# A change to a kernel

A Trainium2 kernel in raw Bass. Each change is traced through the code before it is run; then its result is given, and at the end why.

## The inputs

From the reference program:

~~~python
kernel_name = 'mk_flamingo_gated_d1_seqx_r4_0a0707'
~~~

The reference program's inputs, by name, type and shape:

~~~text
x: float32 [4, 1024, 256]
ctx_768: float32 [4, 154, 192]
mask_BxS2_bk0: bool [4, 154]
g_xattn: float32 [1]
g_ffn: float32 [1]
L0_xattn_W_q: float32 [256, 512]
L0_xattn_W_k: float32 [192, 512]
L0_xattn_W_v: float32 [192, 512]
L0_xattn_W_o: float32 [512, 256]
L0_xattn_b_o: float32 [256]
L0_ffn_gate_w: float32 [32, 256]
L0_ffn_e_bias: float32 [32]
L0_ffn_up_w: float32 [32, 128, 256]
L0_ffn_down_w: float32 [32, 256, 128]
L0_ffn_shared_up_w: float32 [512, 256]
L0_ffn_shared_down_w: float32 [256, 512]
~~~

## The kernel

This version passes the check below. Parts that the changes do not touch are left out, as marked.

~~~python
from contextlib import ExitStack
import concourse.bass as bass
from concourse import mybir
F32 = mybir.dt.float32
BF16 = mybir.dt.bfloat16
I32 = mybir.dt.int32
U32 = mybir.dt.uint32
U8 = mybir.dt.uint8
ALU = mybir.AluOpType
ACT = mybir.ActivationFunctionType
AX_X = mybir.AxisListType.X
P = 128
EPS = 1e-5
BIG = 3.0e38
RSQRT_MAGIC = 1597463007.0
ROUTED_SCALE = 2.5
N_TOK, D = 4096, 256
NB, J = 4, 154
NH, DH, INNER = 8, 64, 512
KC, MC = D // P, INNER // P
NE, NG, GE, TOPG, TOPK = 32, 8, 4, 4, 6
NT = N_TOK // P
TB = 4
# ... lines 24 to 47 stand in the diff
DONE = [-(-((TOPK * P * t + NE * (P - 1)) // P) // 2) for t in SEG_END[:-1]]
# ... lines 49 to 52 left out
def flamingo_block(nc, x, ctx_t, mask, g_xattn, g_ffn, w_q, w_k, w_v, w_o, b_o, gate_t, e_bias,
# ... lines 54 to 59 left out
    with ExitStack() as ctx:
        def sb(name, shape, dt):
            return ctx.enter_context(nc.sbuf_tensor(name, shape, dt))
        def sem(name):
# ... lines 64 to 73 stand in the diff
        gate_w = sb("gate_w", [P, KC, NE], F32)
        cst = sb("cst", [P, C_ALL], F32)
        ident = cst[:, C_EYE:C_EYE + P]
# ... lines 77 to 87 left out
        ones_bf = sb("ones_bf", [P, P], BF16)
        pad_row = sb("pad_row", [P, ROW], F32)
        st1 = sb("st1", [P, 4, 6], F32)
        mv1 = sb("mv1", [P, NT, 2], F32)
# ... lines 92 to 97 stand in the diff
        x1t = sb("x1t", [P, KC, P], F32)
        x_n2 = sb("x_n2", [P, 8, ROW], F32)
        mid = sb("mid", [P, 12 * ROW + 2 * 1024], F32)
# ... lines 101 to 112 stand in the diff
        h_t = att[:, 1536:2048].rearrange("p (r n) -> p r n", r=2)
        x2t = [a.rearrange("p (c n) -> p c n", c=KC) for a in (
            hid_0[:, 0:1024], hid_0[:, 1024:2048], mid[:, 0:1024], mid[:, 1024:2048], mid[:, 2048:3072],
            mid[:, 12 * ROW:12 * ROW + 1024], mid[:, 12 * ROW + 1024:12 * ROW + 2048], att[:, 2560:3584])]
# ... lines 117 to 123 stand in the diff
        rsum = sb("rsum", [P, 2, NH], F32)
# ... lines 125 to 133 left out
        hot_g = sb("hot_g", [P, TB, TOPG, NG], F32)
# ... lines 135 to 142 stand in the diff
        run_d = sb("run_d", [P, NE], F32)
# ... lines 144 to 165 left out
        exp_i = sb("exp_i", [1, N_TILES], I32)
# ... lines 167 to 175 stand in the diff
        s_wq = sem("query_output_weights_loaded")
        s_const = sem("constants_loaded")
        s_mrow = sem("mask_row_loaded")
        s_sh = sem("shared_weights_loaded")
        s_we = [sem(f"expert_weights_loaded_{i}") for i in range(3)]
# ... lines 181 to 187 stand in the diff
        s_ma = sem("map_saved_by_act")
        s_mv = sem("map_saved_by_dve")
# ... lines 190 to 196 stand in the diff
        s_pn = sem("prob_ready")
        s_ptp = sem("prob_t_psum")
        s_pt = sem("prob_t")
        s_av = sem("attn_out_psum")
        s_x1 = sem("residual_ready")
        s_xn2 = sem("normed_2")
        s_x2p = sem("normed_2_t_psum")
        s_x2t = sem("normed_2_t")
# ... lines 205 to 207 left out
        s_dn = sem("shared_out_psum")
# ... lines 209 to 222 stand in the diff
        s_pst = sem("tile_compare_ready")
# ... lines 224 to 239 left out
        s_pl2 = [sem(f"late_parts_loaded_{i}") for i in range(N_LAST)]
# ... lines 241 to 273 stand in the diff
        for g, (kind, b, n) in enumerate(groups):
            first_of.setdefault((kind, b), g)
            last_of[kind, b] = g
        def saved(eng, g):
            return (g + 2) // 2 if eng == 0 else (g + 1) // 2
        @block.sync
        def _(sp):
# ... lines 281 to 290 left out
            for i, (a, b, tiles) in enumerate(((0, EARLY_1, 16), (EARLY_1, EARLY_2, 24), (EARLY_2, NE, 32))):
                sp.wait_ge(s_av, tiles)
                sp.dma_start(w_exp[:, a:b, :], w_moe[:, a:b, :]).then_inc(s_we[i], 16)
            sp.wait_ge(s_end, 1)
            regs = [[sp.alloc_register(f"sp_row_{i}_{j}") for j in range(4)] for i in range(4)]
            for q in range(NE // 4):
                sp.load(regs[q % 4], end_i[0:1, 4 * q:4 * q + 4])
# ... lines 298 to 305 stand in the diff
            def load_rows(p):
# ... lines 307 to 311 left out
                for j in range(2):
                    at = sp.snap(regs[p // 2 % 4][p % 2 * 2 + j], min_val=0, max_val=DUMMY + NE * P)
# ... lines 314 to 324 left out
            for i in range(N_LAST):
                sp.dma_start(sums[:, i, :, :].rearrange("p k d -> p (k d)"), part_tiles[NT - N_LAST + i]).then_inc(s_pl2[i], 16)
            for t in range(PART_LOAD[100], NT - N_LAST):
                store(t)
            sp.wait_ge(s_st, 16 * NT)
# ... lines 330 to 356 stand in the diff
                b = t // TB
                pool.wait_ge(s_slot, b + 1)
# ... lines 359 to 368 stand in the diff
                pool.wait_ge(s_ey[p % 2], p // 2 + 1)
# ... lines 370 to 374 left out
        def _(act):
            A = nc.scalar
            act.dma_start(gates[:, 0:1], g_xattn.partition_broadcast(P)).then_inc(s_const, 16)
            act.dma_start(gates[:, 1:2], g_ffn.partition_broadcast(P)).then_inc(s_const, 16)
            act.dma_start(cst[:], consts).then_inc(s_const, 16)
# ... lines 380 to 421 stand in the diff
                    act.wait_ge(s_av, T)
                n = 256 if g == 2 else 512
                A.activation(prob_t[:, 512 * g:512 * g + n], ps[:, 3 + g % 2, 0:n], ACT.Copy).then_inc(s_pt, 1)
# ... lines 425 to 431 stand in the diff
                A.activation(h, h, ACT.Square).then_inc(s_h, 1)
# ... lines 433 to 442 left out
            def save_x2t(b, j):
                act.wait_ge(s_x2p, 2 * b + j + 1)
                if b == NBLK - 1:
                    act.wait_ge(s_av, NT)
                A.activation(x2t[b][:, :, 256 * j:256 * j + 256].rearrange("p c (t n) -> p c t n", t=2),
                             ps[:, 5 - j, :].rearrange("p (t c n) -> p c t n", t=2, c=KC), ACT.Copy).then_inc(s_x2t, 1)
            def logits_exp(b):
                act.wait_ge(s_lg, b + 1)
# ... lines 451 to 472 stand in the diff
# ... lines 473 to 491 left out
            def save_out(p):
# ... lines 493 to 496 left out
                for j in range(2):
                    ins = A.activation(y_sb[:, p % 4, j * D:(j + 1) * D], ps[:, 6, j * D:(j + 1) * D], ACT.Copy,
                                       scale=pair_w[:, p // 2 % 4, j, 0:1])
                ins.then_inc(s_ey[0], 1)
            def load_parts(t):
                if t in (0, *SEG_END):
                    done = DONE[(0, *SEG_END).index(t)]
# ... lines 504 to 524 left out
            for t in range(NT - N_LAST, NT):
                act.wait_ge(s_fin, t + 1)
                act.dma_start(out_tiles[t], x_all[:, t, :]).then_inc(s_st, 16)
# ... lines 528 to 537 stand in the diff
# ... lines 538 to 549 left out
# ... lines 550 to 597 stand in the diff
                V.tensor_reduce(nmax[:, T % 2, h:h + n], ps[:, q, 0:n * J].rearrange("p (a j) -> p a j", a=n),
                                op=ALU.max, axis=AX_X, negate=True).then_inc(s_max, 1)
            def invert(T):
                dve.wait_ge(s_exp, 3 * T + 3)
                V.reciprocal(rsum[:, T % 2, :], esum[:, T % 2, :]).then_inc(s_rs, 1)
            def residual(T):
                dve.wait_ge(s_av, T + 1)
                V.tensor_tensor(x_all[:, T, :], ps[:, 7, 0:D], x_all[:, T, :], ALU.add).then_inc(s_x1, 1)
                dve.drain()
                V.bn_stats(st2[:], x_all[:, T, :])
                dve.drain()
                V.bn_aggr(mv2[:, T % (2 * TB), :], st2[:])
            def norm_out(b):
# ... lines 611 to 619 stand in the diff
                                    ALU.subtract, ALU.mult).then_inc(s_xn2, 1)
            def add_shared(i, h):
                dve.wait_ge(s_dn, 2 * i + h + 1)
# ... lines 623 to 629 left out
            def router_groups(b):
# ... lines 631 to 700 left out
            def rank_taken(b):
                dve.wait_ge(s_rk, b + 1)
                V.tensor_tensor(slot_e[:], ps[:, 5, 0:P].rearrange("p (t e) -> p t e", t=TB),
                                base_e.unsqueeze(1).broadcast_to([P, TB, NE]), ALU.add).then_inc(s_rkr, 1)
            def router_slots(b):
                V.tensor_reduce(run_d[:], sel[:].rearrange("p t e -> p e t"), op=ALU.add, axis=AX_X)
                dve.drain()
                V.tensor_tensor(live, live, run_d[:], ALU.add)
                V.tensor_tensor(picked[:], hot[:], slot_e[:].unsqueeze(2).broadcast_to([P, TB, TOPK, NE]), ALU.mult)
                dve.drain()
                if TB * (b + 1) in SEG_END[:-1]:
                    seg = SEG_END.index(TB * (b + 1)) + 1
                    V.tensor_copy(run[:, seg * NE:(seg + 1) * NE], live)
# ... lines 714 to 726 stand in the diff
                    norm_in(T + 2)
# ... lines 728 to 746 stand in the diff
            router_slots(6)
# ... lines 748 to 844 left out
            for t in range(NT - N_LAST, NT):
# ... lines 846 to 852 left out
                V.tensor_tensor(x_all[:, t, :], ps[:, t % 4, 0:D], x_all[:, t, :], ALU.add).then_inc(s_fin, 1)
        @block.tensor
        def _(pe):
# ... lines 856 to 888 stand in the diff
                    for c in (2 * n, 2 * n + 1):
                        pairs = [m for m, ch in AV if ch == c]
                        for m in pairs:
                            at = P + c * P - 2 * m * J
# ... lines 893 to 936 stand in the diff
                    if c % 4 == 0:
                        pe.wait_ge(s_pt, 3 * T + c // 4 + 1)
                    ins = M(ps[:, 7, 0:D], prob_t[:, c * P:(c + 1) * P], maps_u[b][:, c, :], start=c == 0, stop=c == NCH - 1)
                ins.then_inc(s_av, 1)
            def normed_2_t(b, j):
                pe.wait_ge(s_xn2, TB * b + 2 * j + 2)
                if j == 1:
                    pe.wait_ge(s_pt, 3 * min(TB * b + 6, NT))
                elif b >= 1:
                    pe.wait_ge(s_rkr, b)
                for i in range(2):
                    T = TB * b + 2 * j + i
                    for c in range(KC):
                        ins = nc.tensor.transpose(ps[:, 5 - j, i * 256 + c * P:i * 256 + (c + 1) * P],
                                                  normed(T)[:, c * P:(c + 1) * P], ident)
                ins.then_inc(s_x2p, 1)
            def logits(b):
                pe.wait_ge(s_x2t, 2 * b + 2)
                for i in range(TB):
                    for c in range(KC):
                        ins = M(ps[:, 5, i * NE:(i + 1) * NE], x2t[b][:, c, i * P:(i + 1) * P], gate_w[:, c, :],
                                start=c == 0, stop=c == KC - 1, skip_group_check=True)
                ins.then_inc(s_lg, 1)
            def ranks(b):
                pe.wait_ge(s_sel, b + 1)
                if b >= 1:
                    pe.wait_ge(s_slot, b)
                o = ps[:, 5, 0:P].rearrange("p (t e) -> p t e", t=TB)
                M(o, tri_bf[:], sel[:], start=True, stop=False, skip_group_check=True)
                M(o, ones_bf[:], live.unsqueeze(1).broadcast_to([P, TB, NE]), start=False, stop=False, skip_group_check=True)
                for i in range(TB - 1):
                    ins = M(o[:, i + 1:TB, :], ones_bf[:], sel[:, i:i + 1, :].broadcast_to([P, TB - 1 - i, NE]),
                            start=False, stop=i == TB - 2, skip_group_check=True)
                ins.then_inc(s_rk, 1)
# ... lines 971 to 980 stand in the diff
                    ins = M(ps[:, s, :], up_sh[:, c, s, :], x2t[i][:, c, :], start=c == 0, stop=c == KC - 1)
                ins.then_inc(s_up, 1)
            def down(i):
# ... lines 984 to 990 stand in the diff
# ... lines 991 to 993 left out
                    ins.then_inc(s_dn, 1)
# ... lines 995 to 1001 left out
            def down_late(t):
                if t % TB == 0:
                    pe.wait_ge(s_h, t + TB)
                if t > TB * GAP:
                    pe.wait_ge(s_acc2, t - TB * GAP)
                for s in range(4):
# ... lines 1008 to 1032 stand in the diff
            normed_2_t(7, 1)
# ... lines 1034 to 1053 left out
            M(ps[:, 5, 256:256 + N_TILES], exp_m[:], inside, start=True, stop=True, skip_group_check=True).then_inc(s_tab, 1)
            for s in range(4):
                up(4, s)
            down(3)
# ... lines 1058 to 1064 stand in the diff
            regs = [[pe.alloc_register(f"pe_exp_{i}_{j}") for j in range(4)] for i in range(2)]
# ... lines 1066 to 1133 left out
def kernel(x, ctx_768, mask_BxS2_bk0, g_xattn, g_ffn, L0_xattn_W_q, L0_xattn_W_k, L0_xattn_W_v, L0_xattn_W_o,
# ... lines 1135 to 1140 left out
    shape = x.shape
    f32 = np.float32
    def by_rows(a, chunks):
        a = np.asarray(a, f32)
# ... lines 1145 to 1150 stand in the diff
    sup = np.asarray(L0_ffn_shared_up_w).reshape(4, P, KC, P).transpose(3, 2, 0, 1).reshape(P, -1)
# ... lines 1152 to 1163 left out
    arrays = {
        "x": x.reshape(-1, D),
# ... lines 1166 to 1172 stand in the diff
        "w_sh": np.concatenate([sup, sdn], axis=1),
# ... lines 1174 to 1186 left out
~~~

## The check

Each version is built for the chip and then run in the instruction-level simulator with its race detector on. The run must end, and the outputs must be finite and agree with the reference within bounds. A version can fail by a data race, a semaphore race, a deadlock, NaN or inf, wrong values, a read of memory that it has not written, or a refusal by the build. The simulator fills memory that was never written with NaN and refuses most reads of bytes that still belong to an earlier tile.

## Change 1, to the kernel above

~~~diff
--- before.py
+++ after.py
@@ -24,24 +24,28 @@
 NBLK = NT // TB
 HJ = NH * J
 NCH = -(-HJ // P)
-BANK_H = (3, 3, 2)
-BANK_0 = (0, 3, 6)
-MAP_HEADS = ([(0, 0), (2, 0), (4, 0)], [(1, 0), (3, 0), (5, 0)], [(6, 0), (6, 1)], [(7, 0), (7, 1)],
-             [(0, 1), (2, 1), (4, 1)], [(1, 1), (3, 1), (5, 1)])
+BANK_H = (3, 2, 3)
+BANK_0 = (0, 3, 5)
+HALVES = ((0, 5), (1, 6), (2, 4), (3, 7))
 REGION = N_TOK + P
 N_TILES = 224
 N_PAIRS = N_TILES // 2
 DUMMY = NE * REGION
 WIN = P + 2 * J + P
-MAP_A, MAP_U = KC * HJ, NCH * D
-MAP = MAP_A + MAP_U
-EARLY_1 = 19
+U_SIZE, K_SIZE = NCH * D, MC * NB * J
+K_AT = NB * U_SIZE
+Q_AT = K_AT + K_SIZE
+PROB_AT = Q_AT + MC * P
+TAIL = NE * 512
+RING_BANKS = (0, 1, 2, 3, 4, 5, 7)
+FIRST_Q = 31
+EARLY_1 = 10
 AV = [(m, c) for m in range(MC) for c in range(NCH) if c * P < (2 * m + 2) * J and (c + 1) * P > 2 * m * J]
 C_EYE, C_IOTA, C_BASE, C_TRI, C_CUM, C_TILE, C_EXP, C_SEG, C_PAD, C_DST = 0, 128, 160, 192, 320, 448, 672, 673, 674, 675
 C_ALL = C_DST + TB * TOPK
 R_ID, R_W, R_TO, R_BASE, ROW = D, D + TOPK, D + 2 * TOPK, D + 3 * TOPK, D + 3 * TOPK + 2
-EARLY_2 = 29
-GAP = 6
+EARLY_2 = 15
+GAP = 7
 NSEG = 4
 ROW_0 = DUMMY - TOPK * N_TOK
 SEG_END = (12, 20, 28, NT)
@@ -64,10 +68,11 @@
             return ctx.enter_context(nc.semaphore(name))
         ps = ctx.enter_context(nc.psum_tensor("ps", [P, 8, 512], F32))
         x_all = sb("x_all", [P, NT, D], F32)
-        big = sb("big", [P, NB * MAP], F32)
-        maps_a = [big[:, b * MAP:b * MAP + MAP_A].rearrange("p (c n) -> p c n", c=KC) for b in range(NB)]
-        maps_u = [big[:, b * MAP + MAP_A:(b + 1) * MAP].rearrange("p (c n) -> p c n", c=NCH) for b in range(NB)]
-        w_exp = big[:, 0:NE * 512].rearrange("p (e n) -> p e n", e=NE)
+        big = sb("big", [P, TAIL + 4 * TB * P + TB * ROW + 560], F32)
+        maps_u = [big[:, b * U_SIZE:(b + 1) * U_SIZE].rearrange("p (c n) -> p c n", c=NCH) for b in range(NB)]
+        k_all = big[:, K_AT:Q_AT].rearrange("p (m n) -> p m n", m=MC)
+        q_t = big[:, Q_AT:PROB_AT].rearrange("p (m n) -> p m n", m=MC)
+        w_exp = big[:, 0:TAIL].rearrange("p (e n) -> p e n", e=NE)
         w_shared = sb("w_shared", [P, 2048], F32)
         up_sh = w_shared[:, 0:1024].rearrange("p (c s n) -> p c s n", c=KC, s=4)
         down_sh = w_shared[:, 1024:2048].rearrange("p (s n) -> p s n", s=4)
@@ -92,6 +97,7 @@
         rstd1 = sb("rstd1", [P, NT], F32)
         nwt = sb("nwt", [P, 3, NT], F32)
         st2 = sb("st2", [P, 6], F32)
+        mask_bf = sb("mask_bf", [P, NB, J], BF16)
         mv2 = sb("mv2", [P, 2 * TB, 2], F32)
         rstd2 = sb("rstd2", [P, TB], F32)
         x_n1 = sb("x_n1", [P, 2, D], F32)
@@ -101,12 +107,12 @@
         ring = mid[:, 0:12 * ROW].rearrange("p (r j d) -> p r j d", r=6, j=2)
         hid = sb("hid", [P, 2, 4, TB * P], F32)
         h_late = hid[:, 1, :, :]
-        h_odd = big[:, NE * 512:NE * 512 + 4 * TB * P].rearrange("p (s n) -> p s n", s=4)
-        h_shared = [h_late, h_odd] * 3 + [h_late] * 2
-        x_n2b = big[:, NE * 512 + 4 * TB * P:NE * 512 + 4 * TB * P + TB * ROW].rearrange("p (t d) -> p t d", t=TB)
+        h_odd = big[:, TAIL:TAIL + 4 * TB * P].rearrange("p (s n) -> p s n", s=4)
+        h_shared = [h_late, h_odd] * 3 + [h_late, h_late]
+        x_n2b = big[:, TAIL + 4 * TB * P:TAIL + 4 * TB * P + TB * ROW].rearrange("p (t d) -> p t d", t=TB)
         hid_0 = hid[:, 0, :, :].rearrange("p s n -> p (s n)")
         att = sb("att", [P, 3 * NCH * P], F32)
-        prob = att[:, 0:2 * NCH * P].rearrange("p (r n) -> p r n", r=2)
+        prob = [att[:, 0:NCH * P], att[:, NCH * P:2 * NCH * P], big[:, PROB_AT:PROB_AT + NCH * P]]
         prob_t = att[:, 2 * NCH * P:3 * NCH * P]
         xt = att[:, 0:1024].rearrange("p (r n) -> p r n", r=2)
         h_tok = att[:, 1024:1536].rearrange("p (r n) -> p r n", r=2)
@@ -117,7 +123,7 @@
         y_sb = hid[:, 0, :, :]
         sums = big[:, 0:N_LAST * TOPK * D].rearrange("p (r k d) -> p r k d", r=N_LAST, k=TOPK)
         parts_sb = [a.rearrange("p (k d) -> p k d", k=TOPK) for a in (
-            big[:, NE * 512:NE * 512 + TOPK * D], big[:, NE * 512 + TOPK * D:NE * 512 + 2 * TOPK * D],
+            big[:, TAIL:TAIL + TOPK * D], big[:, TAIL + TOPK * D:TAIL + 2 * TOPK * D],
             x_n2[:, :, :].rearrange("p t d -> p (t d)")[:, 0:TOPK * D])]
         nmax = sb("nmax", [P, 2, NH], F32)
         esum = sb("esum", [P, 2, NH], F32)
@@ -135,8 +141,7 @@
         masked = sb("masked", [P, TB, NE], F32)
         hot = sb("hot", [P, TB, TOPK, NE], F32)
         picked = sb("picked", [P, TB, TOPK, NE], F32)
-        mask_f = hot[0:1, :, :, :].rearrange("p t k e -> p (t k e)")[:, 0:NB * J].rearrange("p (b j) -> p b j", b=NB)
-        mask_u8 = picked[0:1, :, :, :].rearrange("p t k e -> p (t k e)")[:, 0:NB * J // 4].bitcast(U8).rearrange("p (b j) -> p b j", b=NB)
+        mask_u8 = picked[:, :, :, :].rearrange("p t k e -> p (t k e)")[:, 0:NB * J // 4].bitcast(U8)
         sel = sb("sel", [P, TB, NE], BF16)
         run = sb("run", [P, (NSEG + 1) * NE], BF16)
         live = run[:, NSEG * NE:(NSEG + 1) * NE]
@@ -167,9 +172,8 @@
         end_i = sb("end_i", [1, NE], I32)
         flat = hid[:, :, :, :].rearrange("p a s n -> p (a s n)")
         wk, wv, wq, wo = [flat[:, i * 1024:(i + 1) * 1024].rearrange("p (c n) -> p c n", c=n)
-                          for i, n in enumerate((2, 2, MC, MC))]
+                          for i, n in enumerate((2, 2, KC, MC))]
         ctx_s = prob_t[:, 0:2 * NB * J].rearrange("p (c n) -> p c n", c=2)
-        k_pad = prob[:, :, 0:HJ].rearrange("p b (h j) -> p b h j", h=NH)
         v_pad = mid[:, 0:2 * MC * WIN].rearrange("p (b m w) -> p b m w", b=2, m=MC)
         s_x = [sem(f"x_loaded_{i}") for i in range(4)]
         s_wk = sem("key_value_weights_loaded")
@@ -181,7 +185,6 @@
         s_clr = sem("buffers_cleared")
         s_ready = sem("constants_ready")
         s_tanh = sem("tanh_ready")
-        s_wqc = sem("query_weights_centred")
         s_mask = sem("mask_row_ready")
         s_mfix = sem("maps_completed")
         s_mp = sem("map_psum")
@@ -190,7 +193,10 @@
         s_xn1 = sem("normed_1")
         s_x1p = sem("normed_1_t_psum")
         s_x1t = sem("normed_1_t")
+        s_qp = sem("queries_psum")
+        s_q = sem("queries")
         s_sc = sem("scores_psum")
+        s_half = sem("bank_1_writes_of_row_half")
         s_max = sem("max_ready")
         s_exp = sem("exp_ready")
         s_rs = sem("sum_inverted")
@@ -209,14 +215,13 @@
         s_acc = sem("shared_added")
         s_dn2 = sem("late_shared_out_psum")
         s_acc2 = sem("late_shared_added")
-        s_spare = sem("spare_rows_cleared")
         s_lg = sem("logits_psum")
         s_le = sem("logits_exp")
         s_sel = sem("selection_ready")
         s_rk = sem("rank_psum")
         s_rkr = sem("rank_taken")
         s_slot = sem("slots_ready")
-        s_sca = [sem(f"rows_scattered_{i}") for i in range(2)]
+        s_sca = [sem(f"rows_scattered_{i}") for i in range(3)]
         s_cnt = sem("counts_psum")
         s_til = sem("tiles_ready")
         s_cum = sem("tiles_cumulated_psum")
@@ -241,33 +246,20 @@
         s_pp = sem("parts_psum")
         s_fin = sem("tile_finished")
         s_st = sem("output_stored")
+        norm_sets = [x_n2[:, 0:TB, :], x_n2[:, TB:2 * TB, :], x_n2b]
         def normed(t):
-            return x_n2[:, t % 8, :] if t < NT - TB else x_n2b[:, t % TB, :]
+            return norm_sets[t // TB % 3][:, t % TB, :]
         def normed_blk(b):
-            return x_n2[:, TB * (b % 2):TB * (b % 2) + TB, :] if b < NBLK - 1 else x_n2b
+            return norm_sets[b % 3]
         block = ctx.enter_context(nc.Block())
         def map_groups():
-            for b in range(NB):
-                if b == 0:
+            for b in range(0, NB, 2):
+                for kind in "kv":
                     for m in range(MC):
-                        yield "k", 0, m
-                    for m in range(MC):
-                        yield "v", 0, m
-                for n in range(6):
-                    yield "a", b, n
-                if b == 1:
-                    for m in range(MC):
-                        yield "k", 1, m
-                for n in range(5):
-                    yield "u", b, n
-                if b == 1:
-                    for m in range(MC):
-                        yield "v", 1, m
-        def map_dst(b, n):
-            maps = maps_a[b].rearrange("p c (h j) -> p c h j", h=NH)
-            if n in (2, 3):
-                return maps[:, :, 6 + n % 2, :]
-            return maps[:, n // 4, n % 2:6:2, :]
+                        yield kind, b // 2, m
+                for i in range(2):
+                    for n in range(5):
+                        yield "u", b + i, n
         groups = list(map_groups())
         first_of = {}
         last_of = {}
@@ -298,8 +290,8 @@
                 for j in range(4):
                     at = sp.snap(regs[q % 4][j], min_val=0, max_val=DUMMY)
                     sp.dma_start(rows[bass.ds(at, P), :], pad_row[:]).then_inc(s_zf, 16)
-            for i in range(2):
-                sp.wait_ge(s_sca[i], 16 * 24 * 4)
+            for i in range(3):
+                sp.wait_ge(s_sca[i], 16 * 24 * len(range(i, NBLK, 3)))
             sp.wait_ge(s_zf, 16 * (NE + 1))
             sp.wait_ge(s_row, 1)
             sp.wait_ge(s_up, 4 * 5)
@@ -330,27 +322,23 @@
         @block.gpsimd
         def _(pool):
             nc.gpsimd.memset(v_pad[:, :, :, :], 0.0)
-            nc.gpsimd.memset(prob[:, :, :], 0.0)
+            for r in range(3):
+                nc.gpsimd.memset(prob[r][:, HJ:NCH * P], 0.0)
             nc.gpsimd.memset(pad_row[:], 0.0)
-            nc.gpsimd.memset(x_n2[:, :, R_BASE:ROW], 0.0)
+            for r in range(3):
+                nc.gpsimd.memset(norm_sets[r][:, :, R_BASE:ROW], 0.0)
             nc.gpsimd.memset(skip_m[:], 0.0)
             nc.gpsimd.memset(run[:], 0.0)
-            nc.gpsimd.memset(x_n1[:, :, 0:1], 1.0)
             nc.gpsimd.memset(ones_bf[:], 1.0).then_inc(s_clr, 1)
-            pool.wait_ge(s_mask, 1)
             pool.wait_ge(s_ready, 1)
             for b in range(NB):
-                pool.wait_ge(s_ma, saved(0, last_of["a", b]))
-                pool.wait_ge(s_mv, saved(1, last_of["a", b]))
-                nc.gpsimd.tensor_copy(maps_a[b][0:1, 0, :].rearrange("p (h j) -> p h j", h=NH),
-                                      mask_f[:, b:b + 1, :].broadcast_to([1, NH, J]))
                 pool.wait_ge((s_ma, s_mv)[first_of["u", b] % 2], saved(first_of["u", b] % 2, first_of["u", b]))
                 nc.gpsimd.tensor_tensor(maps_u[b][:, 0, :], maps_u[b][:, 0, :], bias_o[:], ALU.add)
                 nc.gpsimd.tensor_tensor(maps_u[b][0:J - P, 1, :], maps_u[b][0:J - P, 1, :], bias_o[0:J - P, :],
                                         ALU.add).then_inc(s_mfix, 1)
             def normalise(T):
                 pool.wait_ge(s_rs, T + 1)
-                p3 = prob[:, T % 2, 0:HJ].rearrange("p (h j) -> p h j", h=NH)
+                p3 = prob[T % 3][:, 0:HJ].rearrange("p (h j) -> p h j", h=NH)
                 nc.gpsimd.tensor_tensor(p3, p3, rsum[:, T % 2, :].unsqueeze(2).broadcast_to([P, NH, J]),
                                         ALU.mult).then_inc(s_pn, 1)
             def scatter(t):
@@ -359,10 +347,10 @@
                 for k in range(TOPK):
                     nc.gpsimd.indirect_dma_start(
                         rows, bass.IndirectOffsetOnAxis(ap=slots[:, t, k:k + 1], axis=0), normed(t), None
-                    ).then_inc(s_sca[b % 2], 16)
-            for T in range(NT + 10):
-                if T >= 10:
-                    scatter(T - 10)
+                    ).then_inc(s_sca[b % 3], 16)
+            for T in range(NT + 11):
+                if T >= 11:
+                    scatter(T - 11)
                 if T < NT:
                     normalise(T)
             for p in range(N_PAIRS):
@@ -380,42 +368,48 @@
             act.dma_start(bias_o[:], b_o.partition_broadcast(P)).then_inc(s_const, 16)
             act.dma_start(bias_e[:], e_bias.partition_broadcast(P)).then_inc(s_const, 16)
             act.dma_start(gate_w[:], gate_t).then_inc(s_const, 16)
-            act.dma_start(mask_u8, mask.rearrange("(a b) j -> a b j", a=1)).then_inc(s_mrow, 16)
+            act.dma_start(mask_u8, mask.rearrange("b j -> (b j)").partition_broadcast(P)).then_inc(s_mrow, 16)
             act.wait_ge(s_const, 16 * 6)
             A.activation(tanh_g[:], gates[:], ACT.Tanh).then_inc(s_tanh, 1)
             act.drain()
+            def save_x1t(T):
+                act.wait_ge(s_x1p, T + 1)
+                A.activation(x1t[:, :, :].rearrange("p c n -> p (c n)"), ps[:, 6, 0:256], ACT.Copy).then_inc(s_x1t, 1)
+            def save_q(T):
+                act.wait_ge(s_qp, T + 1)
+                A.activation(q_t[:, :, :].rearrange("p m n -> p (m n)"), ps[:, 6, :], ACT.Copy).then_inc(s_q, 1)
             for g, (kind, b, n) in enumerate(groups):
                 if g % 2:
                     continue
-                bank = g % 8
+                bank = RING_BANKS[g % 7]
                 act.wait_ge(s_mp, g + 1)
-                if kind == "a":
-                    src = ps[:, bank, 0:len(MAP_HEADS[n]) * J].rearrange("p (h j) -> p h j", j=J)
-                    A.activation(map_dst(b, n), src, ACT.Copy, scale=DH ** -0.5).then_inc(s_ma, 1)
+                if g == FIRST_Q + 1:
+                    save_x1t(0)
+                if g == FIRST_Q + 3:
+                    save_q(0)
+                if kind == "k":
+                    A.activation(k_all[:, n, 2 * b * J:2 * (b + 1) * J], ps[:, bank, 0:2 * J], ACT.Copy,
+                                 scale=DH ** -0.5).then_inc(s_ma, 1)
                 elif kind == "u":
                     A.activation(maps_u[b][:, 2 * n:2 * n + 2, :].rearrange("p c n -> p (c n)"), ps[:, bank, :],
                                  ACT.Copy, scale=tanh_g[:, 0:1]).then_inc(s_ma, 1)
                 else:
                     if b == 1:
-                        act.wait_ge(s_mp, last_of["a" if kind == "k" else "u", 1] + 1)
+                        act.wait_ge(s_mp, last_of["u", 1] + 1)
                     for i in range(2):
                         r = slice(i * DH, (i + 1) * DH)
                         src = ps[r, bank, 0:2 * J].rearrange("p (b j) -> p b j", b=2)
-                        dst = k_pad[r, :, 2 * n + i, :] if kind == "k" else v_pad[r, :, n, P + i * J:P + (i + 1) * J]
-                        ins = A.activation(dst, src, ACT.Copy)
+                        ins = A.activation(v_pad[r, :, n, P + i * J:P + (i + 1) * J], src, ACT.Copy)
                     ins.then_inc(s_ma, 1)
             def exps(T, q):
                 act.wait_ge(s_max, 3 * T + q + 1)
-                if q == 0 and T >= 2:
-                    act.wait_ge(s_ptp, 3 * T - 3)
+                if q == 0 and T >= 3:
+                    act.wait_ge(s_ptp, 3 * T - 6)
                 for i in range(BANK_H[q]):
                     h = BANK_0[q] + i
-                    ins = A.activation(prob[:, T % 2, h * J:(h + 1) * J], ps[:, q, i * J:(i + 1) * J], ACT.Exp,
+                    ins = A.activation(prob[T % 3][:, h * J:(h + 1) * J], ps[:, q, i * J:(i + 1) * J], ACT.Exp,
                                        bias=nmax[:, T % 2, h:h + 1], accum_out=esum[:, T % 2, h:h + 1])
                 ins.then_inc(s_exp, 1)
-            def save_x1t(T):
-                act.wait_ge(s_x1p, T + 1)
-                A.activation(x1t[:, :, :].rearrange("p c n -> p (c n)"), ps[:, 6, 0:256], ACT.Copy).then_inc(s_x1t, 1)
             def save_prob_t(T, g):
                 act.wait_ge(s_ptp, 3 * T + g + 1)
                 if g == 0 and T >= 1:
@@ -425,7 +419,7 @@
             def hidden(i, s):
                 act.wait_ge(s_up, 4 * i + s + 1)
                 if s == 0 and i >= 2:
-                    act.wait_ge(s_dn, 2 * (i if i == GAP else i - 1))
+                    act.wait_ge(s_dn, 2 * (i - 1))
                 h = h_shared[i][:, s, :]
                 A.activation(h, ps[:, s, :], ACT.Relu).then_inc(s_relu, 1)
                 act.drain()
@@ -451,22 +445,27 @@
                 if b >= 1:
                     act.wait_ge(s_sel, b)
                 A.activation(exp_l[:, :, :].rearrange("p t e -> p (t e)"), ps[:, 5, 0:P], ACT.Exp, scale=-1.0).then_inc(s_le, 1)
-            save_x1t(0)
-            for T in range(NT + 1):
-                if T % 4 == 3 and T >= 7:
-                    logits_exp((T - 7) // 4)
+            for T in range(NT + 2):
                 if T + 1 < NT:
                     save_x1t(T + 1)
-                if T >= 1:
-                    save_prob_t(T - 1, 0)
-                    save_prob_t(T - 1, 1)
-                    save_prob_t(T - 1, 2)
+                if T >= 2:
+                    save_prob_t(T - 2, 0)
                 if T < NT:
-                    for q in range(3):
-                        exps(T, q)
-                if T % 4 == 2 and T >= 6:
-                    save_x2t((T - 6) // 4, 0)
-                    save_x2t((T - 6) // 4, 1)
+                    exps(T, 0)
+                if T >= 2:
+                    save_prob_t(T - 2, 1)
+                    save_prob_t(T - 2, 2)
+                if T < NT:
+                    exps(T, 1)
+                if T % 4 == 0 and T >= 8:
+                    logits_exp((T - 8) // 4)
+                if T + 1 < NT:
+                    save_q(T + 1)
+                if T < NT:
+                    exps(T, 2)
+                if T % 4 == 3 and T >= 7:
+                    save_x2t((T - 7) // 4, 0)
+                    save_x2t((T - 7) // 4, 1)
             for s in range(4):
                 hidden(0, s)
             save_x2t(7, 0)
@@ -528,10 +527,6 @@
         @block.vector
         def _(dve):
             V = nc.vector
-            dve.wait_ge(s_wq, 32)
-            V.tensor_tensor(wq[:, :, 1:D], wq[:, :, 1:D], wq[:, :, 0:1].broadcast_to([P, MC, D - 1]), ALU.subtract)
-            dve.drain()
-            V.memset(wq[:, :, 0:1], 0.0).then_inc(s_wqc, 1)
             def newton(var, y, a, half, tmp):
                 V.tensor_scalar(a, var, EPS, None, ALU.add)
                 V.tensor_scalar(half, var, EPS, -0.5, ALU.add, ALU.mult)
@@ -550,48 +545,55 @@
             dve.wait_ge(s_const, 16 * 6)
             dve.wait_ge(s_tanh, 1)
             dve.wait_ge(s_mrow, 16)
-            V.tensor_scalar(mask_f, mask_u8, -1.0, BIG, ALU.add, ALU.mult).then_inc(s_mask, 1)
+            V.tensor_scalar(mask_bf[:].rearrange("p b j -> p (b j)"), mask_u8, -1.0, BIG / DH, ALU.add, ALU.mult).then_inc(s_mask, 1)
             V.tensor_copy(tri_bf[:], cst[:, C_TRI:C_TRI + P])
             V.tensor_scalar(bias_o[:], bias_o[:], tanh_g[:, 0:1], None, ALU.mult)
             dve.wait_ge(s_clr, 1)
             V.memset(pad_row[:, R_BASE:R_BASE + 1], 1.0)
             V.tensor_copy(exp_m[:], exp_p.broadcast_to([P, P])).then_inc(s_ready, 1)
-            done = 0
+            def stats(t):
+                dve.wait_ge(s_x[t // 8], 16)
+                for i in range(2):
+                    V.bn_stats(st1[:, t % 4 + i, :], x_all[:, t + i, :])
+                dve.drain()
+                for i in range(2):
+                    V.bn_aggr(mv1[:, t + i, :], st1[:, t % 4 + i, :])
+            def norm_in_scale(t):
+                dve.drain()
+                n = slice(t, t + NT // 2)
+                newton(mv1[:, n, 1], rstd1[:, n], nwt[:, 0, n], nwt[:, 1, n], nwt[:, 2, n])
+            def norm_in(T):
+                if T >= 2:
+                    dve.wait_ge(s_x1p, T - 1)
+                V.tensor_scalar(x_n1[:, T % 2, :], x_all[:, T, :], mv1[:, T, 0:1], rstd1[:, T:T + 1],
+                                ALU.subtract, ALU.mult).then_inc(s_xn1, 1)
             for g, (kind, b, n) in enumerate(groups):
                 if g % 2 == 0:
                     continue
-                bank = g % 8
+                bank = RING_BANKS[g % 7]
                 dve.wait_ge(s_mp, g + 1)
-                if kind == "a":
-                    src = ps[:, bank, 0:len(MAP_HEADS[n]) * J].rearrange("p (h j) -> p h j", j=J)
-                    V.tensor_scalar(map_dst(b, n), src, DH ** -0.5, None, ALU.mult).then_inc(s_mv, 1)
+                if kind == "k":
+                    V.tensor_scalar(k_all[:, n, 2 * b * J:2 * (b + 1) * J], ps[:, bank, 0:2 * J], DH ** -0.5, None,
+                                    ALU.mult).then_inc(s_mv, 1)
                 elif kind == "u":
                     V.tensor_scalar(maps_u[b][:, 2 * n:2 * n + 2, :].rearrange("p c n -> p (c n)"), ps[:, bank, :],
                                     tanh_g[:, 0:1], None, ALU.mult).then_inc(s_mv, 1)
                 else:
                     if b == 1:
-                        dve.wait_ge(s_mp, last_of["a" if kind == "k" else "u", 1] + 1)
+                        dve.wait_ge(s_mp, last_of["u", 1] + 1)
                     for i in range(2):
                         r = slice(i * DH, (i + 1) * DH)
                         src = ps[r, bank, 0:2 * J].rearrange("p (b j) -> p b j", b=2)
-                        dst = k_pad[r, :, 2 * n + i, :] if kind == "k" else v_pad[r, :, n, P + i * J:P + (i + 1) * J]
-                        ins = V.tensor_copy(dst, src)
+                        ins = V.tensor_copy(v_pad[r, :, n, P + i * J:P + (i + 1) * J], src)
                     ins.then_inc(s_mv, 1)
-                if g >= 17 and done < NT:
-                    dve.wait_ge(s_x[done // 8], 16)
-                    for i in range(2):
-                        V.bn_stats(st1[:, done % 4 + i, :], x_all[:, done + i, :])
-                    dve.drain()
-                    for i in range(2):
-                        V.bn_aggr(mv1[:, done + i, :], st1[:, done % 4 + i, :])
-                    done += 2
-            dve.drain()
-            newton(mv1[:, :, 1], rstd1[:], nwt[:, 0, :], nwt[:, 1, :], nwt[:, 2, :])
-            def norm_in(T):
-                if T >= 2:
-                    dve.wait_ge(s_x1p, T - 1)
-                V.tensor_scalar(x_n1[:, T % 2, 1:D], x_all[:, T, 1:D], mv1[:, T, 0:1], rstd1[:, T:T + 1],
-                                ALU.subtract, ALU.mult).then_inc(s_xn1, 1)
+                if g >= 7:
+                    stats(g - 7)
+                if g == 21:
+                    norm_in_scale(0)
+                    norm_in(0)
+                    norm_in(1)
+            stats(NT - 2)
+            norm_in_scale(NT // 2)
             def maxima(T, q):
                 dve.wait_ge(s_sc, 3 * T + q + 1)
                 h, n = BANK_0[q], BANK_H[q]
@@ -611,9 +613,9 @@
                 dve.drain()
                 mv = mv2[:, b % 2 * TB:(b % 2 + 1) * TB, :]
                 newton(mv[:, :, 1], rstd2[:], nwt[:, 0, 0:TB], nwt[:, 1, 0:TB], nwt[:, 2, 0:TB])
-                if 2 <= b < NBLK - 1:
-                    dve.wait_ge(s_x2p, 2 * (b - 1))
-                    dve.wait_ge(s_sca[b % 2], 16 * 24 * (b // 2))
+                if b >= 3:
+                    dve.wait_ge(s_x2p, 2 * (b - 2))
+                    dve.wait_ge(s_sca[b % 3], 16 * 24 * (b // 3))
                 for i in range(TB):
                     T = TB * b + i
                     V.tensor_scalar(normed(T)[:, 0:D], x_all[:, T, :], mv[:, i, 0:1], rstd2[:, i:i + 1],
@@ -714,13 +716,11 @@
                 V.tensor_reduce(slot_f[:], picked[:], op=ALU.add, axis=AX_X)
                 dve.drain()
                 V.tensor_copy(slots[:, TB * b:TB * b + TB, :], slot_f[:]).then_inc(s_slot, 1)
-            norm_in(0)
-            norm_in(1)
-            for T in range(NT + 1):
-                if T >= 2:
-                    residual(T - 2)
-                if T % 4 == 1 and T >= 9:
-                    rank_taken((T - 9) // 4)
+            for T in range(NT + 2):
+                if T >= 3:
+                    residual(T - 3)
+                if T % 4 == 2 and T >= 10:
+                    rank_taken((T - 10) // 4)
                 if T < NT:
                     maxima(T, 0)
                 if T + 2 < NT:
@@ -728,19 +728,18 @@
                 if T < NT:
                     maxima(T, 1)
                     maxima(T, 2)
+                if T % 4 == 2 and T >= 10:
+                    router_weights((T - 10) // 4)
+                    router_slots((T - 10) // 4)
+                if T % 4 == 3 and T >= 7:
+                    norm_out((T - 7) // 4)
+                if T % 4 == 0 and T >= 8:
+                    router_groups((T - 8) // 4)
                 if T % 4 == 1 and T >= 9:
-                    router_weights((T - 9) // 4)
-                    router_slots((T - 9) // 4)
-                if T % 4 == 2 and T >= 6:
-                    norm_out((T - 6) // 4)
-                if T % 4 == 3 and T >= 7:
-                    router_groups((T - 7) // 4)
-                if T % 4 == 0 and T >= 8:
-                    router_select((T - 8) // 4)
+                    router_select((T - 9) // 4)
                 if T < NT:
                     invert(T)
             residual(NT - 1)
-            V.memset(x_n2b[:, :, R_BASE:ROW], 0.0).then_inc(s_spare, 1)
             rank_taken(6)
             norm_out(7)
             router_weights(6)
@@ -856,33 +855,34 @@
             M = nc.tensor.matmul
             pe.wait_ge(s_clr, 1)
             pe.wait_ge(s_wk, 16 * 3)
+            def normed_1_t(T):
+                pe.wait_ge(s_xn1, T + 1)
+                if T == 0:
+                    pe.wait_ge(s_ready, 1)
+                else:
+                    pe.wait_ge(s_q, T)
+                for c in range(KC):
+                    ins = nc.tensor.transpose(ps[:, 6, c * P:(c + 1) * P], x_n1[:, T % 2, c * P:(c + 1) * P], ident)
+                ins.then_inc(s_x1p, 1)
+            def queries(T):
+                pe.wait_ge(s_x1t, T + 1)
+                for m in range(MC):
+                    for c in range(KC):
+                        ins = M(ps[:, 6, m * P:(m + 1) * P], wq[:, c, m * P:(m + 1) * P], x1t[:, c, :],
+                                start=c == 0, stop=c == KC - 1, skip_group_check=True)
+                ins.then_inc(s_qp, 1)
             for g, (kind, b, n) in enumerate(groups):
-                bank = g % 8
-                if g >= 8:
-                    pe.wait_ge((s_ma, s_mv)[g % 2], saved(g % 2, g - 8))
+                bank = RING_BANKS[g % 7]
+                if g >= 7:
+                    pe.wait_ge((s_ma, s_mv)[(g - 7) % 2], saved((g - 7) % 2, g - 7))
                 if kind in "kv":
                     w = wk if kind == "k" else wv
                     for c in range(2):
                         ins = M(ps[:, bank, 0:2 * J], w[:, c, n * P:(n + 1) * P], ctx_s[:, c, 2 * b * J:2 * (b + 1) * J],
                                 start=c == 0, stop=c == 1)
-                elif kind == "a":
-                    if n == 0:
-                        pe.wait_ge(s_wqc, 1)
-                        pe.wait_ge(s_ma, saved(0, last_of["k", b // 2]))
-                        pe.wait_ge(s_mv, saved(1, last_of["k", b // 2]))
-                    if n % 2:
-                        continue
-                    if g >= 7:
-                        pe.wait_ge((s_ma, s_mv)[(g + 1) % 2], saved((g + 1) % 2, g - 7))
-                    for i in range(len(MAP_HEADS[n])):
-                        for half in range(2):
-                            h, c = MAP_HEADS[n + half][i]
-                            r = slice(half * DH, (half + 1) * DH)
-                            ins = M(ps[:, (bank + half) % 8, i * J:(i + 1) * J], wq[r, h // 2, c * P:(c + 1) * P],
-                                    k_pad[r, b % 2, h, :], start=True, stop=True, skip_group_check=True)
-                            if half == 0 and i == len(MAP_HEADS[n]) - 1:
-                                ins.then_inc(s_mp, 1)
                 else:
+                    if g == first_of["u", 0]:
+                        pe.wait_ge(s_wq, 32)
                     if n == 0:
                         pe.wait_ge(s_ma, saved(0, last_of["v", b // 2]))
                         pe.wait_ge(s_mv, saved(1, last_of["v", b // 2]))
@@ -893,44 +893,66 @@
                             ins = M(ps[:, bank, c % 2 * D:(c % 2 + 1) * D], v_pad[:, b % 2, m, at:at + P], wo[:, m, :],
                                     start=m == pairs[0], stop=m == pairs[-1], skip_group_check=True)
                 ins.then_inc(s_mp, 1)
+                if g == FIRST_Q:
+                    normed_1_t(0)
+                if g == FIRST_Q + 2:
+                    queries(0)
+            normed_1_t(1)
             pe.wait_ge(s_ma, saved(0, len(groups) - 1))
             pe.wait_ge(s_mv, saved(1, len(groups) - 1))
-            pe.wait_ge(s_ready, 1)
-            def normed_1_t(T):
-                pe.wait_ge(s_xn1, T + 1)
+            pe.wait_ge(s_mask, 1)
+            def bank_free(T, q):
                 if T >= 1:
-                    pe.wait_ge(s_x1t, T)
-                for c in range(KC):
-                    ins = nc.tensor.transpose(ps[:, 6, c * P:(c + 1) * P], x_n1[:, T % 2, c * P:(c + 1) * P], ident)
-                ins.then_inc(s_x1p, 1)
-            def scores(T):
+                    pe.wait_ge(s_exp, 3 * T - 2 + q)
+            def mask_row(b, q):
+                r = slice(DH, 2 * DH) if q == 2 else slice(0, DH)
+                return M(ps[:, q, 0:BANK_H[q] * J].rearrange("p (h j) -> p h j", j=J), ones_bf[r, :],
+                         mask_bf[r, b:b + 1, :].broadcast_to([DH, BANK_H[q], J]), start=True, stop=False,
+                         skip_group_check=True)
+            def head(b, m, half):
+                h = HALVES[m][half]
+                q = 0 if h < BANK_0[1] else 1 if h < BANK_0[2] else 2
+                r = slice(half * DH, (half + 1) * DH)
+                at = (h - BANK_0[q]) * J
+                return M(ps[:, q, at:at + J], q_t[r, m, :], k_all[r, m, b * J:(b + 1) * J], start=False, stop=True,
+                         skip_group_check=True)
+            def scores_0(T):
                 b = T // (NT // NB)
-                pe.wait_ge(s_x1t, T + 1)
-                if T % (NT // NB) == 0:
-                    pe.wait_ge(s_mfix, b + 1)
-                for q, nh in enumerate(BANK_H):
-                    if T >= 1:
-                        pe.wait_ge(s_exp, 3 * T - 2 + q)
-                    n = slice(BANK_0[q] * J, (BANK_0[q] + nh) * J)
-                    for c in range(KC):
-                        ins = M(ps[:, q, 0:nh * J], x1t[:, c, :], maps_a[b][:, c, n], start=c == 0, stop=c == KC - 1,
-                                skip_group_check=True)
-                    ins.then_inc(s_sc, 1)
-                    if q == 1 and T % 4 == 3 and T >= 7:
-                        logits((T - 7) // 4)
+                pe.wait_ge(s_q, T + 1)
+                bank_free(T, 0)
+                mask_row(b, 0)
+                bank_free(T, 2)
+                mask_row(b, 2)
+                mask_row(b, 1).then_inc(s_half, 1)
+                for m in range(2):
+                    head(b, m, 0)
+                    head(b, m, 1)
+                pe.wait_ge(s_half, 2 * T + 1)
+                head(b, 2, 0).then_inc(s_sc, 1)
+                head(b, 2, 1).then_inc(s_half, 1)
+            def scores_1(T):
+                b = T // (NT // NB)
+                pe.wait_ge(s_half, 2 * T + 2)
+                head(b, 3, 0).then_inc(s_sc, 1)
+                head(b, 3, 1).then_inc(s_sc, 1)
             def probs_t(T, g):
                 if g == 0:
                     pe.wait_ge(s_pn, T + 1)
                     if T >= 1:
                         pe.wait_ge(s_pt, 3 * T)
-                elif g == 2:
+                elif g == 1:
+                    if T >= 6:
+                        pe.wait_ge(s_x2t, 2 * ((T - 2) // TB))
+                else:
                     pe.wait_ge(s_pt, 3 * T + 1)
                 for c in range(4 * g, min(4 * g + 4, NCH)):
                     ins = nc.tensor.transpose(ps[:, (3, 4, 3)[g], c % 4 * P:(c % 4 + 1) * P],
-                                              prob[:, T % 2, c * P:(c + 1) * P], ident)
+                                              prob[T % 3][:, c * P:(c + 1) * P], ident)
                 ins.then_inc(s_ptp, 1)
             def attn_out(T):
                 b = T // (NT // NB)
+                if T % (NT // NB) == 0:
+                    pe.wait_ge(s_mfix, b + 1)
                 if T >= 1:
                     pe.wait_ge(s_x1, T)
                 for c in range(NCH):
@@ -971,10 +993,11 @@
             def up(i, s):
                 if i == 0 and s == 0:
                     pe.wait_ge(s_sh, 16)
-                    pe.wait_ge(s_x2t, 2 * GAP)
                     pe.wait_ge(s_exp, 3 * NT)
                 if i == 0 and s == 3:
                     pe.wait_ge(s_pt, 3 * NT)
+                if s == 0:
+                    pe.wait_ge(s_x2t, 2 * i + 2)
                 if i >= 1:
                     pe.wait_ge(s_relu, 4 * i + s - 3)
                 for c in range(KC):
@@ -984,7 +1007,7 @@
                 pe.wait_ge(s_h, 4 * i + 4)
                 for h in range(2):
                     if i == 0:
-                        pe.wait_ge((s_x1t, s_x1)[h], NT)
+                        pe.wait_ge((s_q, s_x1)[h], NT)
                     else:
                         pe.wait_ge(s_acc, 2 * i - 1 + h)
                     for t in (2 * h, 2 * h + 1):
@@ -1008,25 +1031,32 @@
                     ins = M(ps[:, 5, t % 2 * D:(t % 2 + 1) * D], h_late[:, s, t % TB * P:(t % TB + 1) * P], down_sh[:, s, :],
                             start=s == 0, stop=s == 3, skip_group_check=True)
                 ins.then_inc(s_dn2, 1)
-            normed_1_t(0)
-            for T in range(NT + 1):
+            for T in range(NT + 2):
                 if T < NT:
-                    scores(T)
-                else:
+                    scores_0(T)
+                elif T == NT + 1:
                     for s in range(3):
                         up(0, s)
+                if T >= 2:
+                    probs_t(T - 2, 0)
+                if T < NT:
+                    scores_1(T)
                 if T + 1 < NT:
-                    normed_1_t(T + 1)
-                if T >= 1:
-                    probs_t(T - 1, 0)
-                    probs_t(T - 1, 1)
-                    probs_t(T - 1, 2)
-                    attn_out(T - 1)
-                if T % 4 == 2 and T >= 6:
-                    normed_2_t((T - 6) // 4, 0)
-                    normed_2_t((T - 6) // 4, 1)
+                    queries(T + 1)
+                if T >= 2:
+                    probs_t(T - 2, 1)
+                    probs_t(T - 2, 2)
                 if T % 4 == 0 and T >= 8:
-                    ranks((T - 8) // 4)
+                    logits((T - 8) // 4)
+                if T >= 2:
+                    attn_out(T - 2)
+                if T + 2 < NT:
+                    normed_1_t(T + 2)
+                if T % 4 == 3 and T >= 7:
+                    normed_2_t((T - 7) // 4, 0)
+                    normed_2_t((T - 7) // 4, 1)
+                if T % 4 == 1 and T >= 9:
+                    ranks((T - 9) // 4)
             up(0, 3)
             normed_2_t(7, 0)
             up(1, 0)
@@ -1058,7 +1088,10 @@
             for s in range(4):
                 up(5, s)
             down(4)
+            for s in range(4):
+                up(6, s)
             down(5)
+            down(6)
             pe.wait_ge(s_row, 1)
             for i in range(3):
                 pe.wait_ge(s_we[i], 16)
@@ -1145,6 +1178,9 @@
         full = np.zeros((chunks * P, a.shape[1]), f32)
         full[:a.shape[0]] = a
         return full.reshape(chunks, P, -1).transpose(1, 0, 2)
+    def by_halves(a):
+        a = np.asarray(a, f32)
+        return a.reshape(a.shape[0], NH, DH)[:, [h for pair in HALVES for h in pair], :].reshape(a.shape[0], -1)
     up, down = np.asarray(L0_ffn_up_w), np.asarray(L0_ffn_down_w)
     ups = up.transpose(2, 0, 1).reshape(KC, P, NE, P).transpose(1, 2, 0, 3).reshape(P, NE, 2 * P)
     downs = down.transpose(2, 0, 1)
@@ -1166,7 +1202,7 @@
         "ctx_t": by_rows(np.asarray(ctx_768).transpose(2, 0, 1).reshape(-1, NB * J), 2),
         "mask": np.asarray(mask_BxS2_bk0),
         "g_xattn": np.asarray(g_xattn), "g_ffn": np.asarray(g_ffn),
-        "w_q": by_rows(np.asarray(L0_xattn_W_q).T, MC), "w_k": by_rows(L0_xattn_W_k, 2),
+        "w_q": by_rows(by_halves(L0_xattn_W_q), KC), "w_k": by_rows(by_halves(L0_xattn_W_k), 2),
         "w_v": by_rows(L0_xattn_W_v, 2), "w_o": by_rows(L0_xattn_W_o, MC),
         "b_o": np.asarray(L0_xattn_b_o), "gate_t": by_rows(np.asarray(L0_ffn_gate_w).T, KC),
         "e_bias": np.asarray(L0_ffn_e_bias),
~~~

### Trace

1. Hunks in order.
   - Constants: head banks (3,2,3), `HALVES`, `RING_BANKS` without bank 6, `GAP` 7, `EARLY_1/2` 10 and 15.
   - `big` becomes maps_u, k_all, q_t, a third prob buffer and a tail.
   - New `mask_bf`; `prob` is a list of three; `mask_u8` is broadcast to 128 partitions; wq is viewed as KC chunks; k_pad goes.
   - Semaphores s_qp, s_q, s_half are new; s_wqc and s_spare go; s_sca has 3 entries.
   - `norm_sets` has 3 sets; map groups are k, v, u.
   - SP scatter waits; Pool memsets, normalise, and scatter 11 behind.
   - ACT map saves, save_q, loop order, and the hidden wait.
   - DVE mask, stats, norm_in, norm_out waits, loop order.
   - PE queries, map ring, split scores, probs_t waits, `up`/`down` waits, loop order, and up(6)/down(6).
   - Host: by_halves for W_q and W_k.

2. Layout of `big`. HJ=1232, NCH=10, U_SIZE=2560, K_AT=10240, K_SIZE=2464, Q_AT=12704, PROB_AT=13216, and prob[2] ends at 14496, below TAIL=16384. The total is 16384+2048+1104+560=20096, and the old NB*MAP was 4*5024=20096. Does an early expert load hit live maps? Experts 0–9 fill 0:5120, exactly maps 0 and 1, after s_av 16. Experts 10–14 fill 5120:7680, map 2, after 24. The rest follows s_av 32, when keys, queries and prob[2] have all been consumed.

3. Map prologue. There are 36 groups. `RING_BANKS[g % 7]` with the wait on `saved((g - 7) % 2, g - 7)` covers the previous reader of each bank. At g=31 PE runs normed_1_t(0), needing s_xn1 1; DVE gives it after g=21, when stats(0)…stats(14) have filled tiles 0–15, the exact slice `norm_in_scale(0)` uses. ACT does save_x1t(0) once s_mp reaches 33, which PE's g=32 supplies; queries(0) stands after g=33. ACT's save_q(0) needs s_mp 35, from g=34 after queries(0). normed_1_t(1) then finds s_q 1. No cycle. DVE's last odd group g=35 does stats(28); `stats(NT - 2)` takes 30 and 31.

4. Bank 6 and x1t. normed_1_t(T+1) waits s_q T+1, so queries(T) has finished reading x1t and save_q(T) has emptied the bank. queries waits for s_x1t. Can save_q(T+1) overwrite q_t while heads of T read it? It waits s_qp T+2, signalled by queries(T+1), issued after scores_1(T). The Trainium skill's TensorE page states that matmuls start and complete in program order, so those reads are over.

5. Row tiles. The PSUM page warns that different row tiles may not write one bank at once. Heads 0, 1, 2 (lower rows) go to bank 0 with a lower mask row. Heads 5, 6, 7 (upper) go to bank 2 with an upper mask row. Bank 1 mixes: mask row lower, head 4 upper, head 3 lower. At T=0: mask_row(b,1) raises s_half to 1; PE waits `2 * T + 1` = 1 before head(2,1); that raises it to 2; scores_1 waits 2 before head 3. At T=31 the values are 63 and 64. All three bank-1 writes are separated.

6. Score counts. head(2,0)=head 2 completes bank 0 (s_sc 3T+1), head 3 completes bank 1 (3T+2), head 7 bank 2 (3T+3). bank_free for bank 1 is not called; `bank_free(T, 2)` waits s_exp 3T, after ACT's in-order exps of all three banks for T-1, and precedes mask_row(b,1). Each mask row has start=True over the whole 462 or 308 columns, so the heads accumulate onto set bits.

7. Mask value. (mask-1)*BIG/64, summed over 64 ones rows, restores -3e38 up to bf16 rounding below 1%, so it stays finite. PE waits s_mask 1. mask_u8 uses 154 words, 616 bytes, of `picked`. k_all and q_t share the by_halves order, while v keeps natural order and prob is stored by h: consistent.

8. Deeper pipeline. exps(T) reuses prob[T%3] after s_ptp 3(T-2), covering probs_t(T-3). Are rsum and esum, still two deep, safe? ACT's save_prob_t(T-2,0) stands before exps(T,0); it needs probs_t(T-2,0), hence s_pn T-1, hence normalise(T-2) and invert(T-2) done. nmax[T%2] is rewritten after s_sc 3T+1, which follows s_exp 3T. All three close.

9. Banks 3, 4, 5. normed_2_t(b,1) uses bank 4 at T=4b+7 after s_pt 3(4b+6), whose last tile 4b+5 is saved in that same trip. probs_t(4b+6,1) then waits s_x2t 2((4b+4)//4)=2b+2. Bank 5: normed_2_t(b,0) waits s_rkr b; logits waits s_x2t; ranks waits s_sel b+1.

10. Loop trips, looking for a cycle. T=0: queries(1) needs save_x1t(1), first in ACT's trip, and normed_1_t(2) needs save_q(1) after exps(0,1), fed by scores_1(0). Middle, T=12: residual(9) needs attn_out(9), PE trip 11; attn_out(10) needs s_x1 10 from that residual. Scatter(4b) in Pool trip 4b+11 needs router_slots(b) from DVE trip 4b+10. End: T=32 has probs_t(30) and logits(6); T=33 has up(0,0..2) after s_exp 96, attn_out(31), ranks(6); residual(31) follows the DVE loop. Every wait looks backwards.

11. Norm sets. norm_out(b) for b≥3 waits s_x2p 2(b-2), covering block b-3, and s_sca[b%3] 384*(b//3): b=3 gives 1 block, b=7 gives 2 (blocks 1 and 4). No later scatter on that semaphore can be in flight before norm_out(b). SP waits 3, 3 and 2 blocks. The spare columns of all three sets are cleared before s_clr, and x_n2b lies above TAIL, outside the maps, so the removed s_spare has no remaining reader.

12. Shared expert tail. h_late overlays wq and wo, now read until queries(31); hidden(0) waits s_up from up(0,0), later on PE. Block 7 reuses h_late after hidden(6), while down(6) brings s_dn 14. Does down(6) still read? No printed line before down(6) issues up(7), and up(6), down(5), down(6) stand together, so s_up 29 follows down(6) in PE order. Where hidden(6), add_shared(6) and up(7) stand is left out; old down(5) and new down(6) are both GAP-1, consistent with GAP-based loops there.

13. Bank 6 for down(0): `(s_q, s_x1)[h]` at NT replaces s_x1t, matching the new last reader save_q(31). hidden(6) needs down(4), s_dn 10, and waits 10.

14. Weighing: no fault follows from the printed lines. The riskiest new access is bank 1 shared by two row tiles, closed by `pe.wait_ge(s_half, 2 * T + 1)` and `2 * T + 2`. The remaining doubt is the unprinted tail that depends on GAP. The forecast is a pass.

Verdict before the run: it passes the check (chance of passing: 77 in 100).

### Result

The version passed the check. It also gave the right result on a Trainium2 chip.

## Why change 1 passed

A near version failed with a semaphore race:

~~~text
SemaphoreRace: DVE (I-6548) waits for semaphore $151 rows_scattered_0 >= 384, which can be met by Pool (I-2261) (incremented it to 16), Pool (I-2264) (incremented it to 32), Pool (I-2267) (incremented it to 48), Pool (I-2270) (incremented it to 64), Pool (I-2273) (incremented it to 80), Pool (I-2276) (incremented it to 96), Pool (I-2282) (incremented it to 112), Pool (I-2285) (incremented it to 128), Pool (I-2288) (incremented it to 144), Pool (I-2291) (incremented it to 160), Pool (I-2294) (incremented it to 176), Pool (I-2297) (incremented it to 192), Pool (I-2303) (incremented it to 208), Pool (I-2306) (incremented it to 224), Pool (I-2309) (incremented it to 240), Pool (I-2312) (incremen [cut]
~~~

From that version to this one:

~~~diff
--- before.py
+++ after.py
@@ -222,5 +222,5 @@
         s_rkr = sem("rank_taken")
         s_slot = sem("slots_ready")
-        s_sca = [sem(f"rows_scattered_{i}") for i in range(2)]
+        s_sca = [sem(f"rows_scattered_{i}") for i in range(3)]
         s_cnt = sem("counts_psum")
         s_til = sem("tiles_ready")
@@ -291,6 +291,6 @@
                     at = sp.snap(regs[q % 4][j], min_val=0, max_val=DUMMY)
                     sp.dma_start(rows[bass.ds(at, P), :], pad_row[:]).then_inc(s_zf, 16)
-            for i in range(2):
-                sp.wait_ge(s_sca[i], 16 * 24 * 4)
+            for i in range(3):
+                sp.wait_ge(s_sca[i], 16 * 24 * len(range(i, NBLK, 3)))
             sp.wait_ge(s_zf, 16 * (NE + 1))
             sp.wait_ge(s_row, 1)
@@ -348,5 +348,5 @@
                     nc.gpsimd.indirect_dma_start(
                         rows, bass.IndirectOffsetOnAxis(ap=slots[:, t, k:k + 1], axis=0), normed(t), None
-                    ).then_inc(s_sca[b % 2], 16)
+                    ).then_inc(s_sca[b % 3], 16)
             for T in range(NT + 11):
                 if T >= 11:
@@ -616,5 +616,5 @@
                 if b >= 3:
                     dve.wait_ge(s_x2p, 2 * (b - 2))
-                    dve.wait_ge(s_sca[(b - 3) % 2], 16 * 24 * ((b - 3) // 2 + 1))
+                    dve.wait_ge(s_sca[b % 3], 16 * 24 * (b // 3))
                 for i in range(TB):
                     T = TB * b + i
@@ -942,6 +942,6 @@
                         pe.wait_ge(s_pt, 3 * T)
                 elif g == 1:
-                    if T >= 7:
-                        pe.wait_ge(s_x2t, 2 * ((T - 3) // TB))
+                    if T >= 6:
+                        pe.wait_ge(s_x2t, 2 * ((T - 2) // TB))
                 else:
                     pe.wait_ge(s_pt, 3 * T + 1)
~~~

`norm_out(3)` rewrites norm set 0, which block 0's scatters read. Its wait must therefore mean that all 24 scatters of block 0 have landed: 24 × 16 = 384.

In the near version, blocks 0 and 2 both incremented `s_sca[0]` through `s_sca[b % 2]`. `norm_out(3)` waited on `s_sca[(b - 3) % 2]` for 384, the printed `rows_scattered_0 >= 384`. DVE raises `s_slot` for block 2 in trip 18, before `norm_out(3)` in trip 19, so block 2's scatters may already be counting. The listed Pool ids are likely block 0's, with block 2's in the cut part.

Here `s_sca[b % 3]` gives blocks 0, 3 and 6 one semaphore. `dve.wait_ge(s_sca[b % 3], 16 * 24 * (b // 3))` asks for 384 at block 3, and block 3's own scatters need slots that come only after `norm_out(3)`. Block 7 waits for 768, from blocks 1 and 4. SP's totals are 3, 3 and 2 blocks. The last hunk of the diff, the `s_x2t` wait in `probs_t`, guards bank 4 and has no part in this message; step 9 checked it.

The deciding rule, that among equal DMA increments one beyond those a wait is meant for must be ordered after the wait or after the increments it is meant for, is inferred from the message, which lists the increments that can meet the wait. The Trainium skill's DMA page supports it: two DMAs in flight on one semaphore can fill the count early.

The trace in hindsight. The forecast was right. Step 11 decided the matter: "No later scatter on that semaphore can be in flight before norm_out(b)" is the property that the near version lacked. Recounted, block 3 needs 1 block, block 7 needs 2, and SP waits for 3, 3 and 2. Step 14 ranked bank 1 as the riskiest access; the near run points at the scatter count instead. The bank 1 values 63 and 64 also hold. Step 12 rested on left-out lines for hidden(6) and up(7); the pass settles that doubt for these runs.

To carry over. When a buffer rotation goes from two sets to three, recount the DMA completion semaphores too: a wait for a reused set must not share its semaphore with a block that it does not count and whose DMAs can already be in flight, unless their increments are ordered after those that it counts.
